# Attention block rewritten: scores batched per head group, transposed value products with a separate denominator, and a matching layout for the output projection

A Trainium2 kernel in Tile, reviewed for correctness before it was run.

## The reference

~~~python
import numpy as np
import jax
import jax.numpy as jnp
def _softmax(x, axis=-1):
    return jax.nn.softmax(x, axis=axis)
def _gelu(x):
    return jax.nn.gelu(x, approximate=True)
def _silu(x):
    return jax.nn.silu(x)
def _sigmoid(x):
    return jax.nn.sigmoid(x)
def _layernorm(x, axis=-1, eps=1e-05):
    m = jnp.mean(x, axis=axis, keepdims=True)
    v = jnp.var(x, axis=axis, keepdims=True)
    return (x - m) / jnp.sqrt(v + eps)
def _scatter_add(tgt, idx, src, axis=0):
    return tgt.at[idx].add(src)
def _segment_sum(src, seg, n):
    return jax.ops.segment_sum(src, seg, n)
kernel_name = 'mk_macaron_d1_jaxref_r8_9a9d88'
def setup_inputs(seed: int=0):
    np.random.seed(seed)
    _w = jnp.asarray
    def _L0_attn_setup():
        import jax, jax.numpy as jnp
        import numpy as np
        B, T, C = (2, 256, 256)
        NH, NKV, HD = (16, 8, 32)
        SOFTCAP = 50.0
        ROPE_BASE = 10000.0
        def _rotate_half(x):
            x1, x2 = (x[..., :x.shape[-1] // 2], x[..., x.shape[-1] // 2:])
            return jnp.concatenate((-x2, x1), axis=-1)
        def _rope_cos_sin(t, head_dim, dtype):
            inv_freq = 1.0 / ROPE_BASE ** (jnp.arange(0, head_dim, 2, dtype=jnp.int32).astype(jnp.float32) / head_dim)
            pos = jnp.arange(t, dtype=jnp.float32)
            freqs = pos[:, None] * inv_freq[None, :]
            emb = jnp.concatenate((freqs, freqs), axis=-1)
            return (jnp.cos(emb).astype(dtype)[None, None], jnp.sin(emb).astype(dtype)[None, None])
        key = jax.random.key(seed)
        ks = jax.random.split(key, 5)
        s = 0.02
        return {'X': jax.random.normal(ks[0], (B, T, C), dtype=jnp.float32), 'Wq': jax.random.normal(ks[1], (C, NH * HD), dtype=jnp.float32) * s, 'Wk': jax.random.normal(ks[2], (C, NKV * HD), dtype=jnp.float32) * s, 'Wv': jax.random.normal(ks[3], (C, NKV * HD), dtype=jnp.float32) * s, 'Wo': jax.random.normal(ks[4], (NH * HD, C), dtype=jnp.float32) * s}
    _L0_attn_in = _L0_attn_setup()
    def _L0_ffn_setup():
        import jax, jax.numpy as jnp
        import numpy as np
        B, S, H = (2, 256, 256)
        E, K, F = (32, 4, 176)
        FS = 704
        EPS = 1e-06
        CAP = 128
        key = jax.random.key(seed)
        ks = jax.random.split(key, 10)
        s = 0.02
        return {'hidden_states': jax.random.normal(ks[0], (B, S, H), jnp.float32), 'w_norm': 1.0 + 0.02 * jax.random.normal(ks[1], (H,), jnp.float32), 'w_router': s * jax.random.normal(ks[2], (H, E), jnp.float32), 'w_gate': s * jax.random.normal(ks[3], (E, H, F), jnp.float32), 'w_up': s * jax.random.normal(ks[4], (E, H, F), jnp.float32), 'w_down': s * jax.random.normal(ks[5], (E, F, H), jnp.float32), 'sw_gate': s * jax.random.normal(ks[6], (H, FS), jnp.float32), 'sw_up': s * jax.random.normal(ks[7], (H, FS), jnp.float32), 'sw_down': s * jax.random.normal(ks[8], (FS, H), jnp.float32), 'w_shared_gate': s * jax.random.normal(ks[9], (H, 1), jnp.float32)}
    _L0_ffn_in = _L0_ffn_setup()
    _d = {'L0_attn_X': _L0_attn_in['X'], 'L0_attn_Wq': _L0_attn_in['Wq'], 'L0_attn_Wk': _L0_attn_in['Wk'], 'L0_attn_Wv': _L0_attn_in['Wv'], 'L0_attn_Wo': _L0_attn_in['Wo'], 'L0_ffn_w_norm': _L0_ffn_in['w_norm'], 'L0_ffn_w_router': _L0_ffn_in['w_router'], 'L0_ffn_w_gate': _L0_ffn_in['w_gate'], 'L0_ffn_w_up': _L0_ffn_in['w_up'], 'L0_ffn_w_down': _L0_ffn_in['w_down'], 'L0_ffn_sw_gate': _L0_ffn_in['sw_gate'], 'L0_ffn_sw_up': _L0_ffn_in['sw_up'], 'L0_ffn_sw_down': _L0_ffn_in['sw_down'], 'L0_ffn_w_shared_gate': _L0_ffn_in['w_shared_gate']}
    _x0 = _d['L0_attn_X']
    _d['L0_attn_X'] = jax.random.normal(jax.random.fold_in(jax.random.key(seed), 1), (16, 256, 256), dtype=_x0.dtype)
    del _x0
    return _d
def reference(L0_attn_X, L0_attn_Wq, L0_attn_Wk, L0_attn_Wv, L0_attn_Wo, L0_ffn_w_norm, L0_ffn_w_router, L0_ffn_w_gate, L0_ffn_w_up, L0_ffn_w_down, L0_ffn_sw_gate, L0_ffn_sw_up, L0_ffn_sw_down, L0_ffn_w_shared_gate):
    def _L0_attn_ref(X, Wq, Wk, Wv, Wo):
        import jax, jax.numpy as jnp
        import numpy as np
        B, T, C = (2, 256, 256)
        NH, NKV, HD = (16, 8, 32)
        SOFTCAP = 50.0
        ROPE_BASE = 10000.0
        def _rotate_half(x):
            x1, x2 = (x[..., :x.shape[-1] // 2], x[..., x.shape[-1] // 2:])
            return jnp.concatenate((-x2, x1), axis=-1)
        def _rope_cos_sin(t, head_dim, dtype):
            inv_freq = 1.0 / ROPE_BASE ** (jnp.arange(0, head_dim, 2, dtype=jnp.int32).astype(jnp.float32) / head_dim)
            pos = jnp.arange(t, dtype=jnp.float32)
            freqs = pos[:, None] * inv_freq[None, :]
            emb = jnp.concatenate((freqs, freqs), axis=-1)
            return (jnp.cos(emb).astype(dtype)[None, None], jnp.sin(emb).astype(dtype)[None, None])
        b, t, c = X.shape
        n_rep = NH // NKV
        q = (X @ Wq).reshape(b, t, NH, HD).transpose(0, 2, 1, 3)
        k = (X @ Wk).reshape(b, t, NKV, HD).transpose(0, 2, 1, 3)
        v = (X @ Wv).reshape(b, t, NKV, HD).transpose(0, 2, 1, 3)
        cos, sin = _rope_cos_sin(t, HD, X.dtype)
        q = q * cos + _rotate_half(q) * sin
        k = k * cos + _rotate_half(k) * sin
        k = jnp.repeat(k, n_rep, axis=1)
        v = jnp.repeat(v, n_rep, axis=1)
        scale = 256.0 ** (-0.5)
        att = jnp.einsum('bhqd,bhkd->bhqk', q, k) * scale
        att = SOFTCAP * jnp.tanh(att / SOFTCAP)
        causal = jnp.tril(jnp.ones((t, t), dtype=bool))
        att = jnp.where(causal[None, None], att, -jnp.inf)
        att = jax.nn.softmax(att, axis=-1)
        y = jnp.einsum('bhqk,bhkd->bhqd', att, v)
        y = y.transpose(0, 2, 1, 3).reshape(b, t, NH * HD)
        return y @ Wo
    def _L0_ffn_ref(hidden_states, w_norm, w_router, w_gate, w_up, w_down, sw_gate, sw_up, sw_down, w_shared_gate):
        import jax, jax.numpy as jnp
        import numpy as np
        B, S, H = (2, 256, 256)
        E, K, F = (32, 4, 176)
        FS = 704
        EPS = 1e-06
        CAP = 128
        inp = hidden_states
        xf = inp.astype(jnp.float32)
        var = jnp.mean(xf * xf, axis=-1, keepdims=True)
        x = (w_norm * (xf * jax.lax.rsqrt(var + EPS))).astype(inp.dtype)
        Bq, Sq, Hq = x.shape
        x = x.reshape(-1, Hq)
        T = Bq * Sq
        logits = x @ w_router
        probs = jax.nn.softmax(logits.astype(jnp.float32), axis=-1)
        w_topk, sel = jax.lax.top_k(probs, K)
        w_topk = w_topk.astype(x.dtype)
        flat_e = sel.reshape(-1)
        order = jnp.argsort(flat_e)
        sorted_e = flat_e[order]
        counts = jnp.zeros((E,), jnp.int32).at[flat_e].add(1)
        starts = jnp.cumsum(counts) - counts
        pos = jnp.arange(T * K) - starts[sorted_e]
        tok = order // K
        valid = pos < CAP
        dest = jnp.where(valid, pos, CAP)
        buf = jnp.zeros((E, CAP + 1, Hq), x.dtype).at[sorted_e, dest].set(x[tok])
        buf = buf[:, :CAP]
        g = jnp.einsum('ech,ehf->ecf', buf, w_gate)
        u = jnp.einsum('ech,ehf->ecf', buf, w_up)
        y = jnp.einsum('ecf,efh->ech', jax.nn.silu(g) * u, w_down)
        wv = w_topk.reshape(-1)[order] * valid.astype(x.dtype)
        gath = y[sorted_e, jnp.minimum(pos, CAP - 1)]
        out = jnp.zeros((T, Hq), x.dtype).at[tok].add(gath * wv[:, None])
        sh = jax.nn.silu(x @ sw_gate) * (x @ sw_up) @ sw_down
        sh = jax.nn.sigmoid(x @ w_shared_gate) * sh
        out = out + sh
        return inp + out.reshape(Bq, Sq, Hq)
    x = L0_attn_X
    x = x + 0.5 * _L0_ffn_ref(_layernorm(x, axis=-1), L0_ffn_w_norm, L0_ffn_w_router, L0_ffn_w_gate, L0_ffn_w_up, L0_ffn_w_down, L0_ffn_sw_gate, L0_ffn_sw_up, L0_ffn_sw_down, L0_ffn_w_shared_gate)
    x = x + _L0_attn_ref(_layernorm(x, axis=-1), L0_attn_Wq, L0_attn_Wk, L0_attn_Wv, L0_attn_Wo)
    x = x + 0.5 * _L0_ffn_ref(_layernorm(x, axis=-1), L0_ffn_w_norm, L0_ffn_w_router, L0_ffn_w_gate, L0_ffn_w_up, L0_ffn_w_down, L0_ffn_sw_gate, L0_ffn_sw_up, L0_ffn_sw_down, L0_ffn_w_shared_gate)
    return x
_drawn_inputs = setup_inputs
def setup_inputs(seed=0):
    import zlib
    import numpy as np
    out = dict(_drawn_inputs(seed))
    spreads = {}
    factors = {'L0_attn_Wq': 8.0,
     'L0_attn_Wk': 8.0,
     'L0_attn_Wv': 3.769,
     'L0_attn_Wo': 3.772,
     'L0_ffn_w_norm': 8.0,
     'L0_ffn_w_router': 8.0,
     'L0_ffn_w_gate': 8.0,
     'L0_ffn_w_up': 8.0,
     'L0_ffn_w_down': 8.0,
     'L0_ffn_sw_gate': 6.956,
     'L0_ffn_sw_up': 6.87,
     'L0_ffn_sw_down': 6.856,
     'L0_ffn_w_shared_gate': 8.0}
    for name, (base, spread) in spreads.items():
        noise = np.random.default_rng([zlib.crc32(name.encode()), seed]).standard_normal(out[name].shape)
        drawn = base * np.exp(spread * noise) if base else spread * noise
        out[name] = jnp.asarray(drawn.astype(out[name].dtype))
    for name, factor in factors.items():
        out[name] = (out[name] * factor).astype(out[name].dtype)
    return out
~~~

## The kernel before

This version passed the check below.

~~~python
from contextlib import ExitStack
import numpy as np
import concourse.bass as bass
import concourse.tile as tile
from concourse import mybir
from concourse._compat import with_exitstack
F32 = mybir.dt.float32
BF16 = mybir.dt.bfloat16
I32 = mybir.dt.int32
AF = mybir.ActivationFunctionType
ALU = mybir.AluOpType
AX = mybir.AxisListType
PSUM = bass.MemoryType.PSUM
DRAM = bass.MemoryType.DRAM
P = 128
NB, T, C = 16, 256, 256
NTOK = NB * T
NT = NTOK // P
GT = 4
NG = NT // GT
GW = GT * P
NH, NKV, HD = 16, 8, 32
E, TOPK, F = 32, 4, 176
FH = F // 2
FS = 704
FC = [(0, 128), (128, 128), (256, 128), (384, 128), (512, 128), (640, 64)]
CAP = 128
LN_EPS = 1e-5
RMS_EPS = 1e-6
SOFTCAP = 50.0
QK_SCALE = 256.0 ** -0.5
TINY = float(np.finfo(np.float32).tiny)
XW = C + E
_COLS = {}
_n = 0
for _name, _w in [("ident", P), ("rot", P), ("cos", T), ("sin", T), ("triu", P), ("iota", CAP),
                  ("ustrict", NT), ("last", P), ("slot", 1), ("spare", 1), ("base", 1)]:
    _COLS[_name] = (_n, _w)
    _n += _w
NCONST = _n
def _constants():
    k = np.zeros((P, NCONST), np.float32)
    def put(name, value):
        o, w = _COLS[name]
        k[: value.shape[0], o : o + w] = value
    put("ident", np.eye(P))
    rot = np.zeros((P, P))
    for h in range(P // HD):
        for d in range(HD // 2):
            rot[h * HD + d + HD // 2, h * HD + d] = -1.0
            rot[h * HD + d, h * HD + d + HD // 2] = 1.0
    put("rot", rot)
    inv = (1.0 / np.float32(10000.0) ** (np.arange(0, HD, 2).astype(np.float32) / np.float32(HD))).astype(np.float32)
    freqs = np.arange(T, dtype=np.float32)[:, None] * inv[None, :]
    emb = np.concatenate([freqs, freqs], -1)
    put("cos", np.tile(np.cos(emb).T, (P // HD, 1)))
    put("sin", np.tile(np.sin(emb).T, (P // HD, 1)))
    put("triu", np.triu(np.ones((P, P))))
    put("iota", np.tile(np.arange(CAP) + 0.5, (P, 1)))
    put("ustrict", np.triu(np.ones((NT, NT)), 1))
    last = np.zeros((NT, P))
    last[NT - 1] = 1.0
    put("last", last)
    p = np.arange(P)[:, None]
    put("slot", p + 0.5)
    put("spare", p + NTOK - P)
    put("base", p * P)
    return k
@with_exitstack
def macaron_kernel(ctx: ExitStack, tc: tile.TileContext, X, Wq, Wk, Wv, Wo, w_norm, w_router, w_gate, w_up,
                   w_down, sw_gate, sw_up, sw_down, w_shared_gate, consts, out):
    nc = tc.nc
    xf = X.rearrange("b t c -> (b t) c")
    of = out.rearrange("b t c -> (b t) c")
    cpool = ctx.enter_context(tc.tile_pool(name="consts", bufs=1))
    dram = ctx.enter_context(tc.tile_pool(name="dram", bufs=1, space=DRAM))
    stat = ctx.enter_context(tc.tile_pool(name="stat", bufs=4))
    rows = ctx.enter_context(tc.tile_pool(name="rows", bufs=3))
    ps2 = ctx.enter_context(tc.tile_pool(name="ps2", bufs=2, space=PSUM))
    ps1 = ctx.enter_context(tc.tile_pool(name="ps1", bufs=2, space=PSUM))
    kc = cpool.tile([P, NCONST], F32, name="kc")
    nc.sync.dma_start(kc, consts)
    def const(name, parts=P):
        o, w = _COLS[name]
        return kc[:parts, o : o + w]
    ident, rot = const("ident"), const("rot")
    cosb = const("cos").unsqueeze(1).to_broadcast([P, 2, T])
    sinb = const("sin").unsqueeze(1).to_broadcast([P, 2, T])
    slot = const("slot")
    triu = cpool.tile([P, P], BF16, name="triu")
    nc.vector.tensor_copy(triu, const("triu"))
    zero = cpool.tile([P, XW], F32, name="zero")
    nc.gpsimd.memset(zero, 0.0)
    eps_ln = cpool.tile([P, 1], F32, name="eps_ln")
    nc.gpsimd.memset(eps_ln, LN_EPS)
    eps_rms = cpool.tile([P, 1], F32, name="eps_rms")
    nc.gpsimd.memset(eps_rms, RMS_EPS)
    wnorm = cpool.tile([P, C], F32, name="wnorm")
    nc.sync.dma_start(wnorm, w_norm.partition_broadcast(P))
    wr = cpool.tile([P, 2, E + 1], F32, name="wr")
    nc.sync.dma_start(wr[:, :, 0:E], w_router.rearrange("(c p) e -> p c e", p=P))
    nc.sync.dma_start(wr[:, :, E : E + 1], w_shared_gate.rearrange("(c p) e -> p c e", p=P))
    x = cpool.tile([P, NT, C], F32, name="x")
    for g in range(NG):
        nc.sync.dma_start(
            x[:, g * GT : (g + 1) * GT, :], xf[g * GW : (g + 1) * GW, :].rearrange("(t p) c -> p t c", p=P)
        )
    swg = cpool.tile([P, 2, FS], F32, name="swg")
    nc.sync.dma_start(swg, sw_gate.rearrange("(c p) f -> p c f", p=P))
    swu = cpool.tile([P, 2, FS], F32, name="swu")
    nc.sync.dma_start(swu, sw_up.rearrange("(c p) f -> p c f", p=P))
    swd = cpool.tile([P, len(FC), C], F32, name="swd")
    nc.sync.dma_start(swd[:, 0:5, :], sw_down[0:640, :].rearrange("(c p) d -> p c d", p=P))
    nc.sync.dma_start(swd[0:64, 5, :], sw_down[640:FS, :])
    wq = cpool.tile([P, 2, 2, 2, P], F32, name="wq")
    for c in range(2):
        for m in range(2):
            for s in range(2):
                nc.sync.dma_start(
                    wq[:, c, m, s].rearrange("p (i d) -> p i d", d=HD),
                    Wq[c * P : (c + 1) * P, m * 256 : (m + 1) * 256]
                    .rearrange("p (i s d) -> p s i d", s=2, d=HD)[:, s],
                )
    wk = cpool.tile([P, 2, C], F32, name="wk")
    nc.sync.dma_start(wk, Wk.rearrange("(c p) d -> p c d", p=P))
    wv = cpool.tile([P, 2, C], F32, name="wv")
    nc.sync.dma_start(wv, Wv.rearrange("(c p) d -> p c d", p=P))
    wo = cpool.tile([P, 4, C], F32, name="wo")
    nc.sync.dma_start(wo, Wo.rearrange("(c p) d -> p c d", p=P))
    xnT = cpool.tile([P, 2, NTOK], F32, name="xnT")
    mask = cpool.tile([P, E, NT], BF16, name="mask")
    gate = cpool.tile([P, NT], F32, name="gate")
    xtab, acc = [], []
    for n in range(2):
        xt_ = dram.tile([NTOK + CAP, XW], F32, name=f"xtab{n}")
        nc.sync.dma_start(xt_[NTOK:, :], zero)
        ac_ = dram.tile([NTOK + CAP, C], F32, name=f"acc{n}")
        r = (NTOK + CAP) // P
        nc.sync.dma_start(
            ac_.rearrange("(p r) d -> p r d", r=r), zero[:, 0:C].unsqueeze(1).to_broadcast([P, r, C])
        )
        xtab.append(xt_)
        acc.append(ac_)
    def moments(g):
        mv = stat.tile([P, GT, 2], F32, name="mv")
        for t in range(GT):
            st = stat.tile([P, 6], F32, name="st")
            nc.vector.bn_stats(st, x[:, g * GT + t, :])
            nc.vector.bn_aggr(mv[:, t, :], st)
        s1 = stat.tile([P, GT], F32, name="s1")
        nc.scalar.activation(s1, mv[:, :, 1], AF.Sqrt, bias=eps_ln)
        nc.vector.reciprocal(s1, s1)
        return mv, s1
    def route(n, g):
        mv, s1 = moments(g)
        s2 = stat.tile([P, GT], F32, name="s2")
        nc.vector.tensor_mul(s2, s1, s1)
        nc.vector.tensor_mul(s2, s2, mv[:, :, 1])
        nc.scalar.activation(s2, s2, AF.Sqrt, bias=eps_rms)
        nc.vector.reciprocal(s2, s2)
        xr = rows.tile([P, GT, XW], F32, name="xr", bufs=2)
        yield
        for t in range(GT):
            i = g * GT + t
            h = rows.tile([P, C], F32, name="h")
            nc.vector.tensor_scalar(h, x[:, i, :], mv[:, t, 0:1], s1[:, t : t + 1], ALU.subtract, ALU.mult)
            nc.vector.scalar_tensor_tensor(xr[:, t, 0:C], h, s2[:, t : t + 1], wnorm, ALU.mult, ALU.mult)
            nc.vector.scalar_tensor_tensor(x[:, i, :], h, 0.5, x[:, i, :], ALU.mult, ALU.add)
            pt = ps1.tile([P, 2, P], F32, tag="mm", name="pt")
            for c in range(2):
                nc.tensor.transpose(pt[:, c, :], xr[:, t, c * P : (c + 1) * P], ident)
            nc.scalar.copy(xnT[:, :, i * P : (i + 1) * P], pt)
            pl = ps1.tile([P, E + 1], F32, tag="mm", name="pl")
            for c in range(2):
                nc.tensor.matmul(
                    pl, lhsT=xnT[:, c, i * P : (i + 1) * P], rhs=wr[:, c, :], start=(c == 0), stop=(c == 1)
                )
            lg = stat.tile([P, E + 1], F32, name="lg")
            nc.vector.tensor_copy(lg, pl)
            nc.vector.tensor_copy(gate[:, i : i + 1], lg[:, E : E + 1])
            top = stat.tile([P, 8], F32, name="top")
            nc.vector.max(top, lg[:, 0:E])
            nmax = stat.tile([P, 1], F32, name="nmax")
            nc.vector.tensor_scalar_mul(nmax, top[:, 0:1], -1.0)
            ex = stat.tile([P, E], F32, name="ex")
            tot = stat.tile([P, 1], F32, name="tot")
            nc.scalar.activation(ex, lg[:, 0:E], AF.Exp, bias=nmax, accum_out=tot)
            nc.vector.reciprocal(tot, tot)
            pr = stat.tile([P, E + 4], F32, name="pr")
            nc.vector.memset(pr[:, E : E + 4], -1.0)
            nc.vector.tensor_scalar_mul(ex, ex, tot)
            nc.vector.scalar_tensor_tensor(pr[:, 0:E], ex, TINY, ex, ALU.is_ge, ALU.mult)
            nc.vector.max(top, pr[:, 0:E])
            nc.vector.memset(top[:, TOPK:8], -1.0)
            hit = stat.tile([P, E + 4], F32, name="hit")
            nc.vector.match_replace(hit, top, pr, 2.0)
            nc.vector.tensor_single_scalar(mask[:, :, i], hit[:, 0:E], 1.5, ALU.is_gt)
            nc.gpsimd.tensor_copy(xr[:, t, C:XW], pr[:, 0:E])
            yield
        nc.sync.dma_start(xtab[n][g * GW : (g + 1) * GW, :].rearrange("(t p) c -> p t c", p=P), xr)
    def slots(pool, idx):
        EG = 8
        iota = const("iota", NT).unsqueeze(1).to_broadcast([NT, EG, CAP])
        for q in range(E // EG):
            pc = ps2.tile([P, EG, P], F32, tag="big", name="pc")
            for e in range(EG):
                nc.tensor.matmul(pc[:NT, e, :], lhsT=mask[:, q * EG + e, :], rhs=triu, start=True, stop=True)
            cum = pool.tile([NT, EG, P + 1], F32, name="cum")
            nc.scalar.copy(cum[:, :, 0:P], pc[:NT])
            cnt = pool.tile([NT, EG], F32, name="cnt")
            nc.vector.tensor_copy(cnt, cum[:, :, P - 1])
            px = ps1.tile([P, EG], F32, tag="mm", name="px")
            nc.tensor.matmul(px[:NT, :], lhsT=const("ustrict", NT), rhs=cnt, start=True, stop=True)
            lo = pool.tile([NT, EG], F32, name="lo")
            nc.vector.tensor_copy(lo, px[:NT, :])
            hi = pool.tile([NT, EG], F32, name="hi")
            nc.vector.tensor_add(hi, lo, cnt)
            pn = ps1.tile([P, EG], F32, tag="mm", name="pn")
            nc.tensor.matmul(pn, lhsT=const("last", NT), rhs=hi, start=True, stop=True)
            empty = pool.tile([P, EG], F32, name="empty")
            nc.vector.tensor_scalar(empty, pn, slot, const("spare"), ALU.is_le, ALU.mult)
            nc.vector.tensor_add(cum[:, :, 0:P], cum[:, :, 0:P], lo.unsqueeze(2).to_broadcast([NT, EG, P]))
            nc.vector.tensor_copy(cum[:, :, P : P + 1], const("base", NT).unsqueeze(1).to_broadcast([NT, EG, 1]))
            sel = pool.tile([NT, EG, CAP], F32, name="sel")
            nc.vector.tensor_tensor(sel, iota, lo.unsqueeze(2).to_broadcast([NT, EG, CAP]), ALU.is_ge)
            past = pool.tile([NT, EG, CAP], F32, name="past")
            nc.vector.tensor_tensor(past, iota, hi.unsqueeze(2).to_broadcast([NT, EG, CAP]), ALU.is_ge)
            nc.gpsimd.tensor_sub(sel, sel, past)
            row = pool.tile([P, EG], F32, name="row")
            for e0 in range(0, EG, 3):
                ne = min(3, EG - e0)
                pa = ps1.tile([P, 3, P + 1], F32, tag="mm", name="pa")
                for e in range(ne):
                    nc.tensor.matmul(pa[:, e, :], lhsT=sel[:, e0 + e, :], rhs=cum[:, e0 + e, :], start=True, stop=True)
                le = pool.tile([P, 3, P], F32, name="le")
                nc.vector.tensor_single_scalar(le[:, :ne, :], pa[:, :ne, 0:P], slot, ALU.is_le)
                nc.vector.tensor_reduce(row[:, e0 : e0 + ne], le[:, :ne, :], AX.X, ALU.add)
                nc.vector.tensor_add(row[:, e0 : e0 + ne], row[:, e0 : e0 + ne], pa[:, :ne, P])
            nc.vector.tensor_add(idx[:, q * EG : (q + 1) * EG], row, empty)
    def shared(pool, g, sg):
        act = pool.tile([P, len(FC), GW], F32, name="act", bufs=2)
        cols = slice(g * GW, (g + 1) * GW)
        for k, (f0, fw) in enumerate(FC):
            pg = ps2.tile([P, 2, GW], F32, tag="big", name="pg")
            for s, w in enumerate((swg, swu)):
                for c in range(2):
                    nc.tensor.matmul(
                        pg[:fw, s, :], lhsT=w[:, c, f0 : f0 + fw], rhs=xnT[:, c, cols], start=(c == 0), stop=(c == 1)
                    )
            si = pool.tile([P, GW], F32, name="si", bufs=2)
            nc.scalar.activation(si[:fw, :], pg[:fw, 0, :], AF.Silu)
            nc.vector.tensor_mul(act[:fw, k, :], si[:fw, :], pg[:fw, 1, :])
        for t in range(GT):
            i = g * GT + t
            po = ps1.tile([P, C], F32, tag="mm", name="po")
            for k, (f0, fw) in enumerate(FC):
                nc.tensor.matmul(
                    po, lhsT=act[:fw, k, t * P : (t + 1) * P], rhs=swd[:fw, k, :], start=(k == 0),
                    stop=(k == len(FC) - 1),
                )
            nc.vector.scalar_tensor_tensor(x[:, i, :], po, sg[:, i : i + 1], x[:, i, :], ALU.mult, ALU.add)
    def expert(pool, n, e, idx):
        wgu = pool.tile([P, 2, 2, F], F32, name="wgu", bufs=4)
        nc.sync.dma_start(wgu[:, 0], w_gate[e].rearrange("(c p) f -> p c f", p=P))
        nc.sync.dma_start(wgu[:, 1], w_up[e].rearrange("(c p) f -> p c f", p=P))
        wd = pool.tile([FH, 2, C], F32, name="wd", bufs=4)
        nc.sync.dma_start(wd, w_down[e].rearrange("(c p) d -> p c d", p=FH))
        xg = pool.tile([P, XW], F32, name="xg", bufs=4)
        nc.gpsimd.indirect_dma_start(
            out=xg, out_offset=None, in_=xtab[n],
            in_offset=bass.IndirectOffsetOnAxis(ap=idx[:, e : e + 1], axis=0),
            bounds_check=NTOK + CAP - 1, oob_is_err=True,
        )
        pt = ps1.tile([P, 2, P], F32, tag="mm", name="pte")
        for c in range(2):
            nc.tensor.transpose(pt[:, c, :], xg[:, c * P : (c + 1) * P], ident)
        xgT = pool.tile([P, 2, P], F32, name="xgT", bufs=2)
        nc.scalar.copy(xgT, pt)
        pg = ps1.tile([P, 2, 2, P], F32, tag="aux", name="pge")
        for s in range(2):
            for k in range(2):
                for c in range(2):
                    nc.tensor.matmul(
                        pg[:FH, s, k, :], lhsT=wgu[:, s, c, k * FH : (k + 1) * FH], rhs=xgT[:, c, :],
                        start=(c == 0), stop=(c == 1),
                    )
        si = pool.tile([FH, 2, P], F32, name="sie", bufs=2)
        nc.scalar.activation(si, pg[:FH, 0], AF.Silu)
        nc.vector.tensor_mul(si, si, pg[:FH, 1])
        po = ps1.tile([P, C], F32, tag="aux", name="poe")
        for k in range(2):
            nc.tensor.matmul(po, lhsT=si[:, k, :], rhs=wd[:, k, :], start=(k == 0), stop=(k == 1))
        y = pool.tile([P, C], F32, name="y", bufs=3)
        nc.vector.tensor_scalar(y, po, xg[:, C + e : C + e + 1], 0.5, ALU.mult, ALU.mult)
        nc.gpsimd.indirect_dma_start(
            out=acc[n], out_offset=bass.IndirectOffsetOnAxis(ap=idx[:, e : e + 1], axis=0),
            in_=y, in_offset=None, bounds_check=NTOK + CAP - 1, oob_is_err=True, compute_op=ALU.add,
        )
    def experts_and_shared(n):
        with tc.tile_pool(name=f"ffn{n}", bufs=2) as pool:
            idx = pool.tile([P, E], I32, name="idx", bufs=1)
            sg = pool.tile([P, NT], F32, name="sg", bufs=1)
            with tc.tile_pool(name=f"slots{n}", bufs=1) as sp:
                slots(sp, idx)
            nc.scalar.activation(sg, gate, AF.Sigmoid)
            nc.vector.tensor_scalar_mul(sg, sg, 0.5)
            per = -(-E // (NG - 1))
            for g in range(NG):
                shared(pool, g, sg)
                for e in range(g * per, min(E, (g + 1) * per)):
                    expert(pool, n, e, idx)
    def add_experts(pool, n, g):
        a = pool.tile([P, GT, C], F32, name="a", bufs=2)
        nc.sync.dma_start(a, acc[n][g * GW : (g + 1) * GW, :].rearrange("(t p) c -> p t c", p=P))
        nc.gpsimd.tensor_add(x[:, g * GT : (g + 1) * GT, :], x[:, g * GT : (g + 1) * GT, :], a)
    def project(pool, g, made):
        add_experts(pool, 0, g)
        mv, s1 = moments(g)
        hT = pool.tile([P, 2, GW], F32, name="hT", bufs=2)
        v = pool.tile([P, GT, NKV, HD + 1], F32, name="v", bufs=2)
        qT = pool.tile([P, 2, 2, GW], F32, name="qT", bufs=2)
        kT = pool.tile([P, 2, GW], F32, name="kT", bufs=2)
        made.extend([qT, kT, v])
        nc.gpsimd.memset(v[:, :, :, HD : HD + 1], 1.0)
        yield
        for t in range(GT):
            h = rows.tile([P, C], F32, name="h")
            nc.vector.tensor_scalar(
                h, x[:, g * GT + t, :], mv[:, t, 0:1], s1[:, t : t + 1], ALU.subtract, ALU.mult
            )
            pt = ps1.tile([P, 2, P], F32, tag="mm", name="pta")
            for c in range(2):
                nc.tensor.transpose(pt[:, c, :], h[:, c * P : (c + 1) * P], ident)
            nc.vector.tensor_copy(hT[:, :, t * P : (t + 1) * P], pt)
            pv = ps1.tile([P, C], F32, tag="mm", name="pv")
            for c in range(2):
                nc.tensor.matmul(
                    pv, lhsT=hT[:, c, t * P : (t + 1) * P], rhs=wv[:, c, :], start=(c == 0), stop=(c == 1)
                )
            nc.vector.tensor_copy(v[:, t, :, 0:HD], pv.rearrange("p (h d) -> p h d", d=HD))
            yield
        for m in range(2):
            parts = [(kT[:, m, :], wk[:, :, m * P : (m + 1) * P])]
            parts += [(qT[:, m, s, :], wq[:, :, m, s, :]) for s in range(2)]
            for dst, weights in parts:
                pq = ps2.tile([P, 2, GW], F32, tag="big", name="pq")
                for c in range(2):
                    nc.tensor.matmul(
                        pq[:, 0, :], lhsT=weights[:, c, :], rhs=hT[:, c, :], start=(c == 0), stop=(c == 1)
                    )
                q0 = pool.tile([P, GW], F32, name="q0", bufs=2)
                nc.scalar.copy(q0, pq[:, 0, :])
                nc.tensor.matmul(pq[:, 1, :], lhsT=rot, rhs=q0, start=True, stop=True)
                qs = pool.tile([P, 2, T], F32, name="qs", bufs=2)
                nc.vector.tensor_mul(qs, pq[:, 1, :].rearrange("p (b t) -> p b t", t=T), sinb)
                qc = pool.tile([P, 2, T], F32, name="qc", bufs=2)
                nc.gpsimd.tensor_mul(qc, q0.rearrange("p (b t) -> p b t", t=T), cosb)
                nc.vector.tensor_add(dst.rearrange("p (b t) -> p b t", t=T), qs, qc)
                yield
    def attention(pool, g, qT, kT, v, others):
        def scores(b, m, i):
            r = slice(HD * i, HD * (i + 1))
            t0 = b * T
            sc = ps2.tile([P, 8, P], F32, tag="big", name="sc")
            nc.tensor.matmul(
                sc[:, 0:4, :].rearrange("p (h s) t -> p h s t", h=2), lhsT=kT[r, m, t0 : t0 + P],
                rhs=qT[r, m, :, t0 : t0 + T].rearrange("p s (h t) -> p h s t", h=2), start=True, stop=True,
            )
            nc.tensor.matmul(
                sc[:, 4:6, :], lhsT=kT[r, m, t0 + P : t0 + T], rhs=qT[r, m, :, t0 + P : t0 + T],
                start=True, stop=True,
            )
            pt = pool.tile([P, 6, P], F32, name="probs", bufs=4)
            nc.scalar.activation(pt, sc[:, 0:6, :], AF.Tanh, scale=QK_SCALE / SOFTCAP)
            nc.scalar.activation(pt, pt, AF.Exp, scale=SOFTCAP)
            for d in (0, 4):
                nc.gpsimd.affine_select(
                    out=pt[:, d : d + 2, :], in_=pt[:, d : d + 2, :], compare_op=ALU.is_ge, fill=0.0,
                    base=0, pattern=[[0, 2], [1, P]], channel_multiplier=-1,
                )
            return pt
        yn, py = [None, None], [None, None]
        def values(b, m, i, pt):
            for qh in range(2):
                if m == 0 and i == 0:
                    yn[qh] = pool.tile([P, NH, HD], F32, name=f"yn{qh}", bufs=1)
                if i == 0:
                    py[qh] = ps1.tile([P, 8, HD + 1], F32, tag="aux", name=f"py{qh}")
            v0, v1 = v[:, 2 * b, 4 * m + i, :], v[:, 2 * b + 1, 4 * m + i, :]
            for s in range(2):
                o = 2 * i + s
                nc.tensor.matmul(py[0][:, o, :], lhsT=pt[:, s, :], rhs=v0, start=True, stop=True)
                nc.tensor.matmul(py[1][:, o, :], lhsT=pt[:, 2 + s, :], rhs=v0, start=True, stop=False)
                nc.tensor.matmul(py[1][:, o, :], lhsT=pt[:, 4 + s, :], rhs=v1, start=False, stop=True)
            if i < 3:
                return
            for qh in range(2):
                rc = stat.tile([P, 8, 1], F32, name="rc")
                nc.vector.reciprocal(rc, py[qh][:, :, HD : HD + 1])
                nc.vector.tensor_mul(
                    yn[qh][:, 8 * m : 8 * m + 8, :], py[qh][:, :, 0:HD], rc.to_broadcast([P, 8, HD])
                )
        def project_out(b):
            for qh in range(2):
                t = g * GT + 2 * b + qh
                pt = ps1.tile([P, 4, P], F32, tag="mm", name="pty")
                for c in range(4):
                    nc.tensor.transpose(
                        pt[:, c, :], yn[qh][:, 4 * c : 4 * c + 4, :].rearrange("p h d -> p (h d)"), ident
                    )
                yT = pool.tile([P, 4, P], F32, name="yT", bufs=2)
                nc.vector.tensor_copy(yT, pt)
                po = ps1.tile([P, C], F32, tag="mm", name="poa")
                for c in range(4):
                    nc.tensor.matmul(po, lhsT=yT[:, c, :], rhs=wo[:, c, :], start=(c == 0), stop=(c == 3))
                nc.vector.tensor_add(x[:, t, :], po, x[:, t, :])
        ahead = []
        units = [(b, m, i) for b in range(2) for m in range(2) for i in range(4)]
        for u in units + [None] * 2:
            if u is not None:
                ahead.append((u, scores(*u)))
            if len(ahead) > 2 or u is None:
                (b, m, i), pt = ahead.pop(0)
                values(b, m, i, pt)
                if (m, i) == (1, 3):
                    project_out(b)
            for work in others:
                next(work, None)
        run(*others)
    def run(*works):
        for work in works:
            for _ in work:
                pass
    for g in range(NG):
        run(route(0, g))
    experts_and_shared(0)
    with tc.tile_pool(name="attn", bufs=1) as pool:
        made = []
        run(project(pool, 0, made))
        for g in range(NG):
            ready, made, others = made, [], []
            if g + 1 < NG:
                others.append(project(pool, g + 1, made))
            if g:
                others.append(route(1, g - 1))
            attention(pool, g, *ready, others)
        run(route(1, NG - 1))
    experts_and_shared(1)
    with tc.tile_pool(name="last", bufs=2) as pool:
        for g in range(NG):
            add_experts(pool, 1, g)
            nc.sync.dma_start(
                of[g * GW : (g + 1) * GW, :].rearrange("(t p) c -> p t c", p=P), x[:, g * GT : (g + 1) * GT, :]
            )
_INS = ["L0_attn_X", "L0_attn_Wq", "L0_attn_Wk", "L0_attn_Wv", "L0_attn_Wo", "L0_ffn_w_norm", "L0_ffn_w_router",
        "L0_ffn_w_gate", "L0_ffn_w_up", "L0_ffn_w_down", "L0_ffn_sw_gate", "L0_ffn_sw_up", "L0_ffn_sw_down",
        "L0_ffn_w_shared_gate"]
def kernel(**inputs):
    import concourse.bacc as bacc
    from concourse.bass_utils import run_bass_kernel_spmd
    nc = bacc.Bacc("TRN2", target_bir_lowering=False, num_devices=1)
    arrays, args = {}, []
    given = {name: np.ascontiguousarray(inputs[name]) for name in _INS}
    given["constants"] = _constants()
    for name, a in given.items():
        arrays[f"in_{name}"] = a
        args.append(nc.dram_tensor(f"in_{name}", a.shape, mybir.dt.from_np(a.dtype), kind="ExternalInput").ap())
    args.append(nc.dram_tensor("out_0", (NB, T, C), F32, kind="ExternalOutput").ap())
    with tile.TileContext(nc) as tc:
        macaron_kernel(tc, *args)
    return run_bass_kernel_spmd(nc, [arrays], core_ids=[0]).results[0]["out_0"]
~~~

## The change

The attention stage now handles four key heads per step and computes the value product already transposed, so that head features lie on partitions and the output projection needs no TensorE transposes. Each key head writes its own 32-partition strip of one PSUM bank. A parallel product with a tile of ones gives the softmax denominators, which are inverted compactly between two 32×32 VectorE transposes. `Wo` is loaded in the matching (head-in-group, feature) order, and the interleaved projection and routing work advances four steps per unit.

~~~diff
--- before.py
+++ after.py
@@ -124,10 +124,16 @@
     wk = cpool.tile([P, 2, C], F32, name="wk")
     nc.sync.dma_start(wk, Wk.rearrange("(c p) d -> p c d", p=P))
     wv = cpool.tile([P, 2, C], F32, name="wv")
     nc.sync.dma_start(wv, Wv.rearrange("(c p) d -> p c d", p=P))
-    wo = cpool.tile([P, 4, C], F32, name="wo")
-    nc.sync.dma_start(wo, Wo.rearrange("(c p) d -> p c d", p=P))
+    wo = cpool.tile([P, 2, 2, C], F32, name="wo")
+    for i in range(4):
+        nc.sync.dma_start(
+            wo[HD * i : HD * (i + 1)],
+            Wo.rearrange("(m i s d) c -> i d m s c", m=2, i=4, s=2)[i],
+        )
+    ones = cpool.tile([P, HD], F32, name="ones")
+    nc.gpsimd.memset(ones, 1.0)
     xnT = cpool.tile([P, 2, NTOK], F32, name="xnT")
     mask = cpool.tile([P, E, NT], BF16, name="mask")
     gate = cpool.tile([P, NT], F32, name="gate")
     xtab, acc = [], []
@@ -316,13 +322,12 @@
     def project(pool, g, made):
         add_experts(pool, 0, g)
         mv, s1 = moments(g)
         hT = pool.tile([P, 2, GW], F32, name="hT", bufs=2)
-        v = pool.tile([P, GT, NKV, HD + 1], F32, name="v", bufs=2)
+        v = pool.tile([P, GT, NKV, HD], F32, name="v", bufs=2)
         qT = pool.tile([P, 2, 2, GW], F32, name="qT", bufs=2)
         kT = pool.tile([P, 2, GW], F32, name="kT", bufs=2)
         made.extend([qT, kT, v])
-        nc.gpsimd.memset(v[:, :, :, HD : HD + 1], 1.0)
         yield
         for t in range(GT):
             h = rows.tile([P, C], F32, name="h")
             nc.vector.tensor_scalar(
@@ -336,9 +341,9 @@
             for c in range(2):
                 nc.tensor.matmul(
                     pv, lhsT=hT[:, c, t * P : (t + 1) * P], rhs=wv[:, c, :], start=(c == 0), stop=(c == 1)
                 )
-            nc.vector.tensor_copy(v[:, t, :, 0:HD], pv.rearrange("p (h d) -> p h d", d=HD))
+            nc.vector.tensor_copy(v[:, t], pv.rearrange("p (h d) -> p h d", d=HD))
             yield
         for m in range(2):
             parts = [(kT[:, m, :], wk[:, :, m * P : (m + 1) * P])]
             parts += [(qT[:, m, s, :], wq[:, :, m, s, :]) for s in range(2)]
@@ -357,76 +362,79 @@
                 nc.gpsimd.tensor_mul(qc, q0.rearrange("p (b t) -> p b t", t=T), cosb)
                 nc.vector.tensor_add(dst.rearrange("p (b t) -> p b t", t=T), qs, qc)
                 yield
     def attention(pool, g, qT, kT, v, others):
-        def scores(b, m, i):
-            r = slice(HD * i, HD * (i + 1))
+        def scores(b, m):
             t0 = b * T
-            sc = ps2.tile([P, 8, P], F32, tag="big", name="sc")
-            nc.tensor.matmul(
-                sc[:, 0:4, :].rearrange("p (h s) t -> p h s t", h=2), lhsT=kT[r, m, t0 : t0 + P],
-                rhs=qT[r, m, :, t0 : t0 + T].rearrange("p s (h t) -> p h s t", h=2), start=True, stop=True,
+            pa = pool.tile([P, 4, 2, T], F32, name="pa", bufs=2)
+            pb = pool.tile([P, 4, 2, P], F32, name="pb", bufs=2)
+            for dst, k0, w in ((pa, 0, T), (pb, P, P)):
+                for i0 in (0, 2):
+                    sc = ps2.tile([P, 2, 2 * T], F32, tag="big", name="sc")
+                    for j in range(2):
+                        r = slice(HD * (i0 + j), HD * (i0 + j + 1))
+                        nc.tensor.matmul(
+                            sc[:, j, 0 : 2 * w].rearrange("p (s t) -> p s t", s=2),
+                            lhsT=kT[r, m, t0 + k0 : t0 + k0 + P], rhs=qT[r, m, :, t0 + T - w : t0 + T],
+                            start=True, stop=True,
+                        )
+                    part = dst[:, i0 : i0 + 2].rearrange("p j s t -> p j (s t)")
+                    nc.scalar.activation(part, sc[:, :, 0 : 2 * w], AF.Tanh, scale=QK_SCALE / SOFTCAP)
+                    nc.scalar.activation(part, part, AF.Exp, scale=SOFTCAP)
+                    diag = dst[:, i0 : i0 + 2, :, 0:P].rearrange("p j s t -> p (j s) t")
+                    nc.gpsimd.affine_select(
+                        out=diag, in_=diag, compare_op=ALU.is_ge, fill=0.0,
+                        base=0, pattern=[[0, 4], [1, P]], channel_multiplier=-1,
+                    )
+            return pa, pb
+        yT = [None]
+        def values(b, m, pa, pb):
+            if m == 0:
+                yT[0] = pool.tile([P, 2, 2, T], F32, name="yT", bufs=2)
+            y = ps1.tile([P, 2, T], F32, tag="aux", name="y")
+            den = ps1.tile([P, 2, T], F32, tag="aux", name="den")
+            for late in range(2):
+                for dst in (y, den):
+                    for i in range(4):
+                        r = slice(HD * i, HD * (i + 1))
+                        w = ones if dst is den else v[:, 2 * b + late, 4 * m + i, :]
+                        if late:
+                            nc.tensor.matmul(dst[r, :, P:T], lhsT=w, rhs=pb[:, i], start=False, stop=True)
+                        else:
+                            nc.tensor.matmul(dst[r], lhsT=w, rhs=pa[:, i], start=True, stop=False)
+            dT = pool.tile([P, 2 * T // HD, HD], F32, name="dT", bufs=2)
+            nc.vector.transpose(dT.rearrange("p n d -> p (n d)"), den.rearrange("p s t -> p (s t)"))
+            rc = stat.tile([P, 2 * T // HD, 1], F32, name="rc")
+            nc.vector.reciprocal(rc, dT[:, :, 0:1])
+            rb = pool.tile([P, 2 * T // HD, HD], F32, name="rb", bufs=2)
+            nc.vector.transpose(rb, rc.to_broadcast([P, 2 * T // HD, HD]))
+            nc.vector.tensor_mul(
+                yT[0][:, m].rearrange("p s t -> p (s t)"), y.rearrange("p s t -> p (s t)"),
+                rb.rearrange("p n d -> p (n d)"),
             )
-            nc.tensor.matmul(
-                sc[:, 4:6, :], lhsT=kT[r, m, t0 + P : t0 + T], rhs=qT[r, m, :, t0 + P : t0 + T],
-                start=True, stop=True,
-            )
-            pt = pool.tile([P, 6, P], F32, name="probs", bufs=4)
-            nc.scalar.activation(pt, sc[:, 0:6, :], AF.Tanh, scale=QK_SCALE / SOFTCAP)
-            nc.scalar.activation(pt, pt, AF.Exp, scale=SOFTCAP)
-            for d in (0, 4):
-                nc.gpsimd.affine_select(
-                    out=pt[:, d : d + 2, :], in_=pt[:, d : d + 2, :], compare_op=ALU.is_ge, fill=0.0,
-                    base=0, pattern=[[0, 2], [1, P]], channel_multiplier=-1,
-                )
-            return pt
-        yn, py = [None, None], [None, None]
-        def values(b, m, i, pt):
-            for qh in range(2):
-                if m == 0 and i == 0:
-                    yn[qh] = pool.tile([P, NH, HD], F32, name=f"yn{qh}", bufs=1)
-                if i == 0:
-                    py[qh] = ps1.tile([P, 8, HD + 1], F32, tag="aux", name=f"py{qh}")
-            v0, v1 = v[:, 2 * b, 4 * m + i, :], v[:, 2 * b + 1, 4 * m + i, :]
-            for s in range(2):
-                o = 2 * i + s
-                nc.tensor.matmul(py[0][:, o, :], lhsT=pt[:, s, :], rhs=v0, start=True, stop=True)
-                nc.tensor.matmul(py[1][:, o, :], lhsT=pt[:, 2 + s, :], rhs=v0, start=True, stop=False)
-                nc.tensor.matmul(py[1][:, o, :], lhsT=pt[:, 4 + s, :], rhs=v1, start=False, stop=True)
-            if i < 3:
-                return
-            for qh in range(2):
-                rc = stat.tile([P, 8, 1], F32, name="rc")
-                nc.vector.reciprocal(rc, py[qh][:, :, HD : HD + 1])
-                nc.vector.tensor_mul(
-                    yn[qh][:, 8 * m : 8 * m + 8, :], py[qh][:, :, 0:HD], rc.to_broadcast([P, 8, HD])
-                )
         def project_out(b):
             for qh in range(2):
                 t = g * GT + 2 * b + qh
-                pt = ps1.tile([P, 4, P], F32, tag="mm", name="pty")
-                for c in range(4):
-                    nc.tensor.transpose(
-                        pt[:, c, :], yn[qh][:, 4 * c : 4 * c + 4, :].rearrange("p h d -> p (h d)"), ident
-                    )
-                yT = pool.tile([P, 4, P], F32, name="yT", bufs=2)
-                nc.vector.tensor_copy(yT, pt)
                 po = ps1.tile([P, C], F32, tag="mm", name="poa")
                 for c in range(4):
-                    nc.tensor.matmul(po, lhsT=yT[:, c, :], rhs=wo[:, c, :], start=(c == 0), stop=(c == 3))
+                    nc.tensor.matmul(
+                        po, lhsT=yT[0][:, c // 2, c % 2, qh * P : (qh + 1) * P], rhs=wo[:, c // 2, c % 2, :],
+                        start=(c == 0), stop=(c == 3),
+                    )
                 nc.vector.tensor_add(x[:, t, :], po, x[:, t, :])
         ahead = []
-        units = [(b, m, i) for b in range(2) for m in range(2) for i in range(4)]
-        for u in units + [None] * 2:
+        units = [(b, m) for b in range(2) for m in range(2)]
+        for u in units + [None]:
             if u is not None:
                 ahead.append((u, scores(*u)))
-            if len(ahead) > 2 or u is None:
-                (b, m, i), pt = ahead.pop(0)
-                values(b, m, i, pt)
-                if (m, i) == (1, 3):
+            if len(ahead) > 1 or u is None:
+                (b, m), pab = ahead.pop(0)
+                values(b, m, *pab)
+                if m == 1:
                     project_out(b)
             for work in others:
-                next(work, None)
+                for _ in range(4):
+                    next(work, None)
         run(*others)
     def run(*works):
         for work in works:
             for _ in work:
~~~

## The check

The check is the build for the chip, then a run in the instruction-level simulator with its race detector on. The run must end, and the outputs must be finite and agree with the reference within bounds. The ways it can end:

A. it passes
B. a data race: two accesses to the same memory (SBUF, PSUM or DRAM) that nothing orders, a PSUM bank conflict among them
C. a semaphore race: a wait that different increments can meet, or an increment or clear that is not ordered with a wait and can change what the wait sees
D. deadlock or hang: instructions wait on each other for ever, whether the build finds the cycle, the simulator stops, or the run times out
E. NaN or inf turns up in an output or on the way
F. wrong values: finite, but they differ from the reference by more than the check allows
G. a read of memory that was never written or still holds another tile's data, or an access out of bounds
H. the build refuses the kernel: no space, an operand or instruction that the hardware rules do not allow, or a check of the builder such as low-precision accumulation
I. the chip stops the program with an error

## The review, before the run

**SBUF space (least trusted).** The new tiles are much larger than those they replace. All figures are bytes per partition.

- `consts` pool: `x` 32768, `xnT` 32768, `swg` and `swu` 11264, `swd` 6144, `wq` 4096, `wk` and `wv` 4096, `wo` 4096. Also `kc` 4768, `mask` 2048, `zero` 1152, `wnorm` 1024, and about 860 for the rest, `ones` included. The sum is about 105,090.
- `stat`: about 896 × 4 = 3,584.
- `rows`: `h` 1024 × 3 plus `xr` 4608 × 2 = 12,288.

These pools stay open for the whole kernel and total about 120,960.

The `attn` pool now holds, at two buffers each:

- `hT` 8192, `v` 8192, `qT` 16384, `kT` 8192
- `q0`, `qs` and `qc` 12288 together, `a` 8192
- `pa` 16384, `pb` 8192, `yT` 8192, `dT` 4096, `rb` 4096

That is 102,400, so the attention phase needs about 223,360 bytes, or 218 KiB.

The Trainium skill's "SBUF — State Buffer" page gives 224 KiB active per partition on trn2. About 208 KiB (212,992 bytes) remains after the 16 KiB DMA-descriptor scratch. The demand is over by roughly 10 KB.

The old attention tiles were `probs` 12288, `yn0` and `yn1` 4096, and `yT` 4096, with `v` at 8448. The old phase therefore needed about 202,880 bytes, which fits. The FFN pools need only about 60 KB plus a 14 KB `slots` pool, so `attn` is the peak. Nothing in the change releases `xnT`, `swg`, `swu` or `swd` during attention.

**DMA shape of `wo`.** `Wo.rearrange("(m i s d) c -> i d m s c", ...)[i]` leaves a source of [32, 2, 2, 256] with strides 65536 for `m` and 8192 for `s`. These do not merge, so it is a four-dimensional source. Every earlier load has at most three dimensions, and `wq` is split over `c`, `m` and `s` to stay there. This is a second, weaker chance of refusal. The index order itself is right: head = 8m + 2i + s.

**PSUM banks.** `big` is 2 × 2 banks, `mm` 2 and `aux` 2, so all eight are used. `sc[:, j, 0:2*w]` stays within bank j. `y` and `den` are 512 fp32 each, one bank apiece. Each takes one `aux` slot and frees it after the last VectorE read, so the slots cannot cycle into a deadlock.

**Accumulation.** Four groups are open in one bank, but `dst[r]` puts each in its own 32-partition quadrant. The Trainium skill's "PSUM — Partial Sum Buffer" page says such groups are independent. The first product writes all 512 columns with `start=True`; the late one adds only on `P:T`. All columns are written before any read.

**Causal mask.** `pa` covers keys 0–127 against all 256 queries, and its first 128 queries hold the diagonal. `pb` covers the second key block against the last 128 queries. `pattern=[[0, 4], [1, P]]` with multiplier −1 keeps query ≥ key. The `(j s)` merge is regular because the `j` stride is 2w.

**Denominator.** `den` repeats along each 32-row strip. After the first transpose, `dT[32i+b, n, 0]` is the sum for column 32n+b. The second transpose of the broadcast reciprocal puts it back on every feature row. The values are correct.

**Buffers in flight.** `ahead` holds at most two units, and `values` pops one before the third `scores`, so two buffers of `pa` and `pb` suffice. `yT` is allocated at m = 0 and read by `project_out` at m = 1.

**Interleaving.** Five passes × 4 steps give 20 `next` calls. `project` needs 12 and `route` 6, and `run(*others)` drains any rest. `made` is filled before its use.

**Ordering and numerics.** Cross-engine waits are all generated. `Exp` of at most 50 is finite in fp32, and every query keeps its diagonal key, so no denominator is zero.

The dataflow looks correct. The space count does not close.

Chances: A 0.12, B 0.01, C 0.01, D 0.02, E 0.01, F 0.03, G 0.02, H 0.77, I 0.01.

Forecast: H

## The result

The version was refused by the build.

~~~text
ValueError: Not enough space for pool "attn" with 100 kb per partition, max_allocated=0 in MemoryType.SB. There was 89.71875 kb per partition left
  Pool allocated at kernel.py:445
  line 478, in kernel: macaron_kernel(tc, *args)
~~~

## The repair

A later version passed the same check. Against the failing version:

~~~diff
--- before.py
+++ after.py
@@ -126,11 +126,12 @@
     wv = cpool.tile([P, 2, C], F32, name="wv")
     nc.sync.dma_start(wv, Wv.rearrange("(c p) d -> p c d", p=P))
     wo = cpool.tile([P, 2, 2, C], F32, name="wo")
-    for i in range(4):
-        nc.sync.dma_start(
-            wo[HD * i : HD * (i + 1)],
-            Wo.rearrange("(m i s d) c -> i d m s c", m=2, i=4, s=2)[i],
-        )
+    for m in range(2):
+        for i in range(4):
+            nc.sync.dma_start(
+                wo[HD * i : HD * (i + 1), m],
+                Wo.rearrange("(m i s d) c -> m i d s c", m=2, i=4, s=2)[m, i],
+            )
     ones = cpool.tile([P, HD], F32, name="ones")
     nc.gpsimd.memset(ones, 1.0)
     xnT = cpool.tile([P, 2, NTOK], F32, name="xnT")
@@ -315,14 +316,14 @@
                 shared(pool, g, sg)
                 for e in range(g * per, min(E, (g + 1) * per)):
                     expert(pool, n, e, idx)
-    def add_experts(pool, n, g):
-        a = pool.tile([P, GT, C], F32, name="a", bufs=2)
+    def add_experts(pool, n, g, bufs):
+        a = pool.tile([P, GT, C], F32, name="a", bufs=bufs)
         nc.sync.dma_start(a, acc[n][g * GW : (g + 1) * GW, :].rearrange("(t p) c -> p t c", p=P))
         nc.gpsimd.tensor_add(x[:, g * GT : (g + 1) * GT, :], x[:, g * GT : (g + 1) * GT, :], a)
     def project(pool, g, made):
-        add_experts(pool, 0, g)
+        add_experts(pool, 0, g, 1)
         mv, s1 = moments(g)
-        hT = pool.tile([P, 2, GW], F32, name="hT", bufs=2)
+        hT = pool.tile([P, 2, GW], F32, name="hT", bufs=1)
         v = pool.tile([P, GT, NKV, HD], F32, name="v", bufs=2)
         qT = pool.tile([P, 2, 2, GW], F32, name="qT", bufs=2)
         kT = pool.tile([P, 2, GW], F32, name="kT", bufs=2)
@@ -401,11 +402,11 @@
                             nc.tensor.matmul(dst[r, :, P:T], lhsT=w, rhs=pb[:, i], start=False, stop=True)
                         else:
                             nc.tensor.matmul(dst[r], lhsT=w, rhs=pa[:, i], start=True, stop=False)
-            dT = pool.tile([P, 2 * T // HD, HD], F32, name="dT", bufs=2)
+            dT = pool.tile([P, 2 * T // HD, HD], F32, name="dT", bufs=1)
             nc.vector.transpose(dT.rearrange("p n d -> p (n d)"), den.rearrange("p s t -> p (s t)"))
             rc = stat.tile([P, 2 * T // HD, 1], F32, name="rc")
             nc.vector.reciprocal(rc, dT[:, :, 0:1])
-            rb = pool.tile([P, 2 * T // HD, HD], F32, name="rb", bufs=2)
+            rb = pool.tile([P, 2 * T // HD, HD], F32, name="rb", bufs=1)
             nc.vector.transpose(rb, rc.to_broadcast([P, 2 * T // HD, HD]))
             nc.vector.tensor_mul(
                 yT[0][:, m].rearrange("p s t -> p (s t)"), y.rearrange("p s t -> p (s t)"),
@@ -456,7 +457,7 @@
     experts_and_shared(1)
     with tc.tile_pool(name="last", bufs=2) as pool:
         for g in range(NG):
-            add_experts(pool, 1, g)
+            add_experts(pool, 1, g, 2)
             nc.sync.dma_start(
                 of[g * GW : (g + 1) * GW, :].rearrange("(t p) c -> p t c", p=P), x[:, g * GT : (g + 1) * GT, :]
             )
~~~

## Which parts matter

Each of these was run through the same check:

- only the part of the repair at lines 129 to 133 (from `for i in range(4):`) of the failing version: was refused by the build, as before
- only the part of the repair at lines 404 to 404 (from `dT = pool.tile([P, 2 * T // HD, HD], F32, name="dT", bufs=2)`) of the failing version: was refused by the build, as before
- only the part of the repair at lines 408 to 408 (from `rb = pool.tile([P, 2 * T // HD, HD], F32, name="rb", bufs=2)`) of the failing version: was refused by the build, as before
- the repair without its part at lines 129 to 133 (from `for i in range(4):`) of the failing version: was refused by the build ("ValueError: Unable to balance aps with more than 3 dims for APs wo_116 and in_L0_attn_Wo with shapes [32, 4, 1, 256] and [32, 2, 2, 256]; aps [[1024, 32], [256, 4], [1, 1], [1, 256]] and [[256, 32], [65536, 2], [8192, 2], [1, 256]] /   Generated at kernel.py:130 /   line 477, in kernel: with tile.TileContext(nc) as tc:")
- the repair without its part at lines 404 to 404 (from `dT = pool.tile([P, 2 * T // HD, HD], F32, name="dT", bufs=2)`) of the failing version: was refused by the build, as before
- the repair without its part at lines 408 to 408 (from `rb = pool.tile([P, 2 * T // HD, HD], F32, name="rb", bufs=2)`) of the failing version: was refused by the build, as before

## Why

The build refuses the version because the SBUF pool of the attention phase is larger than the space left. The pool opened by `with tc.tile_pool(name="attn", bufs=1) as pool:` asks for 100 KiB per partition, and 89.71875 KiB remain.

The 100 KiB follow from the code. All tiles here are float32, and the figures are bytes per partition with their `bufs` counted.

- From `project`: `hT` 8192, `v` 8192, `qT` 16384, `kT` 8192.
- Also from `project`: `q0`, `qs` and `qc` 12288 together, and `a` 8192.
- From `values` and `scores`: `pa` 16384, `pb` 8192, `yT` 8192, `dT` 4096, `rb` 4096.

The sum is 102,400 bytes, which is the tool's 100 kb. The shortage is 10.28125 KiB.

The change caused it. The old pool held `probs` (12288), the two `yn` tiles (4096), a smaller `yT` (4096) and a `v` of 8448. It came to 82,176 bytes, or 80.25 KiB. The new attention tiles added 20,480 bytes and the narrower `v` saved 256. Meanwhile `consts`, `stat` and `rows` stay open for the whole kernel.

The repair lowers four buffer counts in this pool from two to one.

- `a`: saves 4096.
- `hT`: saves 4096.
- `dT`: saves 2048.
- `rb`: saves 2048.

That is 12 KiB, so the pool becomes 88 KiB and fits with 1.71875 KiB to spare. This cures the fault, since the tiles really take less memory.

The runs agree with the arithmetic. The `dT` line alone or the `rb` line alone leaves 98 KiB, and both were refused as before. The repair without either one leaves 90 KiB, still 0.28125 KiB too much, and both were refused as before. Dropping only the `a` part or only the `hT` part would leave 92 KiB, so those are needed as well by the same count; this was not run.

The `wo` lines have nothing to do with the reported message: alone, they leave the refusal as it was. They remove a second fault that the first one hid. With the rest of the repair in place and the old load kept, the build stopped with "Unable to balance aps with more than 3 dims".

The source slice `Wo.rearrange("(m i s d) c -> i d m s c", m=2, i=4, s=2)[i]` has shape [32, 2, 2, 256]. Its `m` step of 65536 and `s` step of 8192 do not merge, because two steps of 8192 make 16384. Looping over `m` outside leaves [32, 2, 256], which has three dimensions.

The printed traces fit this order. The space error arises inside `macaron_kernel(tc, *args)`. The balancing error names `with tile.TileContext(nc) as tc:`, so it is raised at that block, which schedules on exit.

`add_experts(pool, 1, g, 2)` only keeps the `last` pool at two buffers and plays no part in either refusal.

The evidence does not say whether another choice of tiles to shrink would also pass, nor what the single buffers cost in time.

## On a chip

No program is built, so nothing runs on a chip, but the limit has a physical ground. By the Trainium skill's "SBUF — State Buffer" page about 208 KiB per partition remain after the DMA-descriptor scratch, and this phase needs about 218 KiB, so some of its tiles would have to lie over that scratch. For the four-dimensional `wo` load only the builder's objection is shown; nothing shown says what a chip would do with it.

## The review in hindsight

The forecast was right, and the step that decided it was adding up every tile of `attn` with its `bufs`. Its "102,400" is exactly the tool's 100 kb. Its estimate of the open pools, "about 120,960", leaves 92,032 bytes of 212,992, against the 91,872 the tool reports. The shortage it named, "roughly 10 KB", was 10,528 bytes.

It also counted the old phase at "about 202,880 bytes, which fits". That tied the refusal to the change and checked the method against a version known to pass.

The second refusal was found too. The review gave the source shape [32, 2, 2, 256], both strides, and the statement that they do not merge. Its one weakness is the label "a second, weaker chance of refusal": with the space repaired, that load is refused in its own right. The message was not available beforehand, but the pattern was already in the code, where the `wq` load is split into DMAs of at most three dimensions.

"The dataflow looks correct" also held. The repaired version passes with the same masks, accumulation flags and transposes.

## What to carry to other kernels

When a rewrite batches more work per step, add up every tile of the pool again, with its `bufs`, on top of the pools that stay open, and compare the sum with the usable partition space. A version that passed is a good check on the count. For a DMA from a rearranged DRAM view, write out the step and count of each dimension and see which merge: here the builder refused a pair that needed more than three. A first refusal can hide a second, so finish reviewing the remaining loads after finding one.
